# A change to a kernel

A Trainium2 kernel in raw Bass. Each change is traced through the code before it is run; then its result is given, and at the end why.

## The inputs

From the reference program:

~~~python
kernel_name = 'mk_vit_tower_postln_d1_tok_img768_r4_138674'
~~~

The reference program's inputs, by name, type and shape:

~~~text
x: float32 [8, 3, 512, 192]
L0_tok_freq_bands: float32 [6]
L0_tok_W: float32 [192, 6912]
L0_attn_w_qkv: float32 [576, 192]
L0_attn_b_qkv: float32 [576]
L0_attn_w_proj: float32 [192, 192]
L0_attn_b_proj: float32 [192]
L0_ffn_gate_w: float32 [8, 192]
L0_ffn_w13: float32 [8, 1024, 192]
L0_ffn_w2: float32 [8, 192, 512]
L0_ffn_norm_w: float32 [8, 192]
~~~

## The kernel

This version passes the check below. Parts that the changes do not touch are left out, as marked.

~~~python
from contextlib import ExitStack
import concourse.bass as bass
from concourse import mybir
F32 = mybir.dt.float32
F32R = mybir.dt.float32r
U32 = mybir.dt.uint32
ALU = mybir.AluOpType
ACT = mybir.ActivationFunctionType
AX = mybir.AxisListType
P = 128
BATCHES = 8
SEQ = 512
TILES = SEQ // P
TOKENS = BATCHES * SEQ
D = 192
HALF = D // 2
VALUES = 3 * D
BANDS = 6
XCHUNKS = 5
# ... lines 20 to 26 stand in the diff
SLOTS = E * CAP
ROW = D + 1
NOWHERE = 1 << 20
ROUND = 12582912.0
TWO_PI = 6.283185
# ... lines 32 to 42 stand in the diff
def place(i, u):
    if isinstance(i, int) and i == 0:
        return (1 + u) % 2, (1 + u) // 2
    return (u + 1) % 2, UNITS // 2 * i + (1 - TAIL_UNITS + u) // 2
def first_a(i):
# ... lines 48 to 56 stand in the diff
    with ExitStack() as keep:
        sb = lambda name, shape: keep.enter_context(nc.sbuf_tensor(name, shape, F32))
# ... lines 59 to 70 stand in the diff
        sem = lambda name: ctx.enter_context(nc.semaphore(name))
        wk = sb("wk", [P, KTILES, D])
        fb = sb("fb", [P, 9])
        xt = sb("xt", [P, XCHUNKS, SEQ])
        turn = sb("turn", [P, RING_T, SEQ])
        frac = sb("frac", [P, RING_T, SEQ])
# ... lines 77 to 94 stand in the diff
        mv = sb("mv", [P, TILES, 2])
        rstd = sb("rstd", [P, TILES])
        h1 = sb("h1", [P, TILES, D])
# ... lines 98 to 101 left out
        gw = sb("gw", [HALF, 2, E])
        lg = sb("lg", [P, TILES, E])
# ... lines 104 to 107 left out
        both = sb("both", [P, TILES, E])
# ... lines 109 to 117 left out
        pair = [ps(f"pair{j}", [P, 2, 512]) for j in range(2)]
        psO = ps("psO", [P, 512])
        psM = ps("psM", [P, 512])
        loaded = sem("loaded")
# ... lines 122 to 126 left out
        preset = sem("preset")
        turn_in, frac_in = sem("turn_in"), sem("frac_in")
        sine_arg, cosine_arg = sem("sine_arg"), sem("cosine_arg")
        feat_in, feat_free = sem("feat_in"), sem("feat_free")
# ... lines 131 to 138 stand in the diff
        h1_in, h1_saved, z_free = sem("h1_in"), sem("h1_saved"), sem("z_free")
        ss_in, rz_in = sem("ss_in"), sem("rz_in")
        picks_in, z_in = sem("picks_in"), sem("z_in")
        scattered = sem("scattered")
        norm_step, tail_step = sem("norm_step"), sem("tail_step")
# ... lines 144 to 151 stand in the diff
            return pair[p]
        def has_left(eng, i, u):
            p, n = place(i, u)
            eng.wait_ge(left[p], n + 2)
        @block.sync
        def _(sp):
            per = KTILES // WPIECES
            sp.dma_start(xt[:, 0, :], x[0, :, 0, :]).then_inc(x_in[0], 16)
            for j in range(WPIECES):
                sp.dma_start(wk[:, j * per:(j + 1) * per, :], wtok[:, j * per:(j + 1) * per, :]).then_inc(wk_in[j], 16)
# ... lines 162 to 168 stand in the diff
            rows = buf.rearrange("(p s) d -> p (s d)", p=P)
            n = 20 * ROW
            for j in range(SLOTS // P // 20):
                sp.dma_start(rows[:, j * n:(j + 1) * n],
                             pr[:, :, :, :].rearrange("p a b s -> p (a b s)")[:, 0:n]).then_inc(filled, 16)
            rows = ybuf.rearrange("(p s) d -> p (s d)", p=P)
            n = QUADS * SEQ
            for j in range(8):
                sp.dma_start(rows[:, j * n:(j + 1) * n],
                             osb[:, :, :].rearrange("p q s -> p (q s)")).then_inc(filled, 16)
            def load_x(bt):
                for c in range(XCHUNKS):
                    last = min(6 * (c + 1), ANGLES)
                    sp.wait_ge(turn_in, (bt - 1) * ANGLES + last)
                    sp.wait_ge(frac_in, (bt - 1) * ANGLES + last)
                    sp.dma_start(xt[:, c, :], x[bass.ds(bt, 1), :, c, :].rearrange("a p s -> (a p) s")).then_inc(x_in[c], 16)
            def save_h1(j):
                sp.wait_ge(h1_in, j + 1)
                sp.dma_start(h1d[bass.ds(j, 1)].rearrange("a p n -> (a p) n"),
                             h1[:, :, :].rearrange("p t d -> p (t d)")).then_inc(h1_saved, 16)
# ... lines 189 to 194 left out
            sp.wait_ge(h1_saved, (BATCHES + 1) * 16)
        @block.vector
        def _(dve):
            def band(a):
                return (a // BANDS, a % BANDS) if a < 4 * BANDS else (4, BANDS + a - 4 * BANDS)
            def turns(bt, a):
# ... lines 201 to 205 left out
                nc.vector.tensor_scalar(turn[:, a % RING_T, :], xt[:, c, :], fb[:, f:f + 1], ROUND,
                                        ALU.mult, ALU.add).then_inc(turn_in, 1)
            def angle(bt, a):
                if a == 0:
                    turns(bt, 0)
                s = a % RING_T
                dve.wait_ge(turn_in, bt * ANGLES + a + 1)
                dve.wait_ge(frac_in, bt * ANGLES + a + 1)
                nc.vector.scalar_tensor_tensor(out=frac[:, s, :], in0=turn[:, s, :], scalar=ROUND,
                                               in1=frac[:, s, :], op0=ALU.subtract,
                                               op1=ALU.subtract).then_inc(sine_arg, 1)
                if a + 1 < ANGLES:
                    turns(bt, a + 1)
# ... lines 219 to 227 stand in the diff
                nc.vector.stream_shuffle(den[:, :], osb[:, q, :], [16 + m % 16 for m in range(32)]).then_inc(norm_step, 1)
# ... lines 229 to 235 stand in the diff
                steps = [0]
                def step(ins):
                    steps[0] += 1
# ... lines 239 to 241 left out
                p = filled_up(dve, i, u0)
                dve.wait_ge(hres_in, j + 1)
                nc.vector.tensor_tensor(r[:, :, :], p[:, :, :].rearrange("p b (t n) -> p (b t) n", n=256)[:, :, 0:D],
                                        hres[:, :, :], ALU.add).then_inc(left[place(i, u0)[0]], 1)
# ... lines 246 to 249 left out
                dve.sem_inc(alone, 1)
# ... lines 251 to 253 left out
                for a in T_ANGLES[0]:
                    ahead(a)
                dve.wait_ge(rstd_in, j + 1)
                dve.wait_ge(h1_saved, j * 16 + 16)
                for t in range(TILES):
# ... lines 259 to 265 stand in the diff
                dve.wait_ge(z_free, j + 1)
                for t in range(TILES):
                    nc.vector.tensor_scalar(z[:, t, :, 0:D], h1[:, t, :].unsqueeze(1).to_broadcast([P, TOPK, D]),
                                            rz[:, t:t + 1], 2.0, ALU.mult, ALU.mult)
                step(nc.vector.tensor_scalar(z[:, :, :, D].bitcast(U32),
                                             dst[:, :].rearrange("p (t k) -> p t k", k=TOPK), 0.0, None, ALU.add))
                after_step()
                step(nc.vector.tensor_scalar(dst[:, :], dst[:, :], float(SEQ * TOPK), None, ALU.add))
                p = filled_up(dve, i, u0 + 2)
                nc.vector.tensor_copy(lg[:, :, :], p[:, 0, 0:TILES * E].rearrange("p (t e) -> p t e", e=E)
                                      ).then_inc(left[place(i, u0 + 2)[0]], 1)
                has_left(dve, i, u0 + 2)
                dve.sem_inc(alone, 1)
# ... lines 279 to 281 left out
                dve.sem_inc(alone, 1)
# ... lines 283 to 299 left out
                dve.sem_inc(picks_in, 1)
# ... lines 301 to 303 left out
                nc.vector.tensor_copy(posx[:, :, :], p[:, 0, 0:TILES * E].rearrange("p (t e) -> p t e", e=E)
                                      ).then_inc(left[place(i, u0 + 3)[0]], 1)
# ... lines 306 to 317 left out
                step(nc.vector.tensor_tensor(sidx_f[:, :], pos[:, :], base[:, :], ALU.add))
                after_step()
                step(nc.vector.tensor_tensor(sidx[:, :], sidx_f[:, :], far[:, :], ALU.add))
                after_step()
                dve.sem_inc(z_in, 1)
                for a in T_ANGLES[3]:
                    ahead(a)
                assert steps[0] == TAIL_STEPS, steps[0]
            def attention(i, bt, has_tail=True):
# ... lines 327 to 357 stand in the diff
                    w = first_a(i) + u
                    p = filled_up(dve, i, w)
                    nc.vector.tensor_reduce(mx[:, t:t + 2, hd], p[:, :, :], AX.X, ALU.max
                                            ).then_inc(left[place(i, w)[0]], 1)
# ... lines 362 to 368 stand in the diff
            nc.vector.memset(osb[:, :, :], 0.0).then_inc(fills, 1)
            dve.wait_ge(fills, 2)
            nc.vector.memset(pr[:, :, :, :].rearrange("p a b s -> p (a b s)")[:, 0:20 * ROW]
# ... lines 372 to 403 stand in the diff
            attention(BATCHES - 1, None)
            normalise(BATCHES - 1, QUADS - 1)
            tail(BATCHES - 1, BATCHES - 1, UNITS - 1, None)
        @block.scalar
        def _(act):
            def product(bt, a):
# ... lines 410 to 414 left out
                nc.scalar.activation(frac[:, a % RING_T, :], xt[:, c, :], ACT.Copy,
                                     scale=fb[:, f:f + 1]).then_inc(frac_in, 1)
            def features(bt, a):
                s = a % RING_T
                act.wait_ge(sine_arg, bt * ANGLES + a + 1)
                act.wait_ge(feat_free, bt * KTILES + 2 * a + 1)
                nc.scalar.activation(feat[:, 2 * a % RING_F, :], frac[:, s, :], ACT.Sin,
                                     scale=-TWO_PI).then_inc(feat_in, 1)
                act.wait_ge(cosine_arg, bt * ANGLES + a + 1)
                act.wait_ge(feat_free, bt * KTILES + 2 * a + 2)
                nc.scalar.activation(feat[:, (2 * a + 1) % RING_F, :], turn[:, s, :], ACT.Sin,
                                     bias=cst[:, C_HPI:C_HPI + 1], scale=-TWO_PI).then_inc(feat_in, 1)
                if a + RING_T < ANGLES:
                    product(bt, a + RING_T)
            def embedding_leaves(bt):
# ... lines 430 to 434 left out
                nc.scalar.activation(h[:, :, :], tokacc[:, :, 0:D], ACT.Copy).then_inc(h_in, 1)
            def tail(j, bt):
                ahead = lambda a: bt is not None and a + 2 < ANGLES and features(bt, a + 2)
                for a in T_ANGLES[0]:
                    ahead(a)
                act.wait_ge(h1_in, j + 1)
                act.wait_ge(z_free, j + 1)
                for t in range(TILES):
                    last = nc.scalar.activation(z[:, t, 0, 0:D], h1[:, t, :], ACT.Square, accum_out=ss[:, t:t + 1])
                last.then_inc(ss_in, 1)
                for gap in T_ANGLES[1:]:
                    for a in gap:
# ... lines 447 to 476 stand in the diff
                        ahead(a)
# ... lines 478 to 484 stand in the diff
                    nc.scalar.activation(osb[:, q, :], psO[:, :], ACT.Copy).then_inc(osb_in, 1)
                ub = first_b(i, bt is not None)
                for n in range(NPV):
                    act.wait_ge(pr_free, i * NPV + n + 1)
                    for j in range(2):
                        u = ub + 2 * n + j
                        p = filled_up(act, i, u)
                        nc.scalar.activation(pr[:, n % 2, 2 * j:2 * j + 2, :], p[:, :, :], ACT.Exp,
                                             scale=HD ** -0.5).then_inc(left[place(i, u)[0]], 1)
                    if n % TILES == 0 and n > 0:
                        leave(n // TILES - 1)
                leave(QUADS - 1)
            act.dma_start(fb[:, :], fband).then_inc(fband_in, 16)
            act.dma_start(cst[:, :], consts).then_inc(const_in, 16)
            act.wait_ge(fband_in, 16)
            for a in range(RING_T):
                product(0, a)
# ... lines 502 to 510 stand in the diff
            attention(BATCHES - 1, None)
            tail(BATCHES - 1, None)
        @block.tensor
        def _(pe):
# ... lines 515 to 526 left out
            def pair_free(i, u):
                p, n = place(i, u)
                pe.wait_ge(left[p], n + 1)
                return pair[p]
            def transposes(src, p):
# ... lines 532 to 535 left out
                last.then_inc(full, 1)
            def tail(j, i, u0, bt):
                angle = lambda a: bt is not None and embed(bt, a)
                pe.wait_ge(onorm_in, j * QUADS + QUADS)
                p = pair_free(i, u0)
# ... lines 541 to 547 stand in the diff
                    angle(a)
                pe.wait_ge(h1_in, j + 1)
                transposes(h1, pair_free(i, u0 + 1))
                for a in T_ANGLES[1]:
                    angle(a)
                has_left(pe, i, u0 + 1)
# ... lines 554 to 560 stand in the diff
                    angle(a)
                pe.wait_ge(picks_in, j + 1)
                p = pair_free(i, u0 + 3)
                nc.tensor.matmul(p[:, 0, 0:TILES * E], cst[:, C_UP:C_UP + P],
                                 both[:, :, :].rearrange("p t e -> p (t e)"), start=True, stop=False)
                nc.tensor.matmul(p[:, 0, 0:TILES * E], cst[:, C_ONE:C_ONE + P],
                                 run[:, 0:TILES, :].rearrange("p t e -> p (t e)"), start=False, stop=True).then_inc(full, 1)
                for a in T_ANGLES[3]:
# ... lines 569 to 602 stand in the diff
                        angle(a)
                has_left(pe, i, first_a(i) + A_UNITS - 1)
                for t in range(TILES):
                    last = nc.tensor.matmul(psM[HALF:P, t * P:(t + 1) * P], mx[:, t, :], ident, start=True, stop=True)
                last.then_inc(mrow_full, 1)
                if bt is not None:
                    pe.wait_ge(h_in, bt + 1)
                    transposes(h, pair_free(i, first_a(i) + A_UNITS))
                pe.wait_ge(mrow_in, i + 1)
                ub = first_b(i, bt is not None)
                def weigh(n):
                    q, t = n // TILES, n % TILES
                    has_left(pe, i, ub + 2 * n)
                    has_left(pe, i, ub + 2 * n + 1)
                    if t == 0 and not (isinstance(i, int) and i * QUADS + q == 0):
                        pe.wait_ge(osb_in, i * QUADS + q)
                    for j in range(4):
                        last = nc.tensor.matmul(psO[32 * j:32 * j + 32, :], v[:, t, 4 * q + j, :], pr[:, n % 2, j, :],
                                                start=(t == 0), stop=(t == TILES - 1))
# ... lines 622 to 634 stand in the diff
                weigh(NPV - 1)
            pe.sem_inc(feat_free, RING_F)
# ... lines 637 to 645 stand in the diff
            attention(0, 1, has_tail=False)
            with pe.Fori(1, BATCHES - 1) as i:
                has_left(pe, i - 1, UNITS - B_UNITS - 1)
                attention(i, i + 1)
            has_left(pe, BATCHES - 2, UNITS - B_UNITS - 1)
# ... lines 651 to 653 left out
        def _(pool):
            nhalf = cst[:, C_NHALF:C_NHALF + TILES]
            def keep_h(i):
                pool.wait_ge(h_in, i + 1)
                pool.sem_inc(alone, 1)
                nc.gpsimd.tensor_copy(hres[:, :, :], h[:, :, :]).then_inc(hres_in, 1)
            def tail(j):
                pool.wait_ge(var_in, j + 1)
                pool.sem_inc(alone, 1)
                nc.gpsimd.tensor_scalar(rstd[:, :], mv[:, :, 1], 1e-5, None, ALU.add).then_inc(pool_step, 1)
# ... lines 664 to 666 left out
                pool.sem_inc(alone, 1)
                nc.gpsimd.tensor_scalar(rz[:, :], ss[:, :], 4.0 / D, 1e-6, ALU.mult, ALU.add).then_inc(pool_step, 1)
                pool.wait_ge(pool_step, j * POOL_STEPS + 2)
                nc.gpsimd.tensor_tensor(rz[:, :], rz[:, :], nhalf, ALU.pow).then_inc(rz_in, 1)
            def scatter(j):
                pool.wait_ge(z_in, j + 1)
                pool.sem_inc(alone, 1)
# ... lines 674 to 681 left out
                pool.sem_inc(z_free, 1)
            pool.sem_inc(z_free, 1)
# ... lines 684 to 692 left out
def experts(nc, nw, w13, w2, buf, ybuf, h1d, cst, h1_all, cw, gap_all, kept_all):
    NG, GS = 5, 2 * P
    CH = HID // P
    PG = 2 * NG
    NT = BATCHES * TILES
    with ExitStack() as ctx:
        sb = lambda name, shape, dt=F32: ctx.enter_context(nc.sbuf_tensor(name, shape, dt))
        ps = lambda name, shape: ctx.enter_context(nc.psum_tensor(name, shape, F32))
        sem = lambda name: ctx.enter_context(nc.semaphore(name))
# ... lines 702 to 742 left out
        def _(sp):
            def weights(ep, p):
                if not (isinstance(ep, int) and ep == 0):
                    sp.wait_ge(wl_in, 3 * (2 * ep + p) - 3)
                sp.dma_start(w13r[p][:, :, :], w13[bass.ds(2 * ep + p, 1)].rearrange("a p k n -> (a p) k n")).then_inc(w_in[p], 16)
                sp.dma_start(w2r[p][:, :, :], w2[bass.ds(2 * ep + p, 1)].rearrange("a p k n -> (a p) k n")).then_inc(w_in[p], 16)
            def rows(ep, m):
                if m >= NG or not (isinstance(ep, int) and ep == 0):
                    sp.wait_ge(y_out[(m + 1) % 2], 32 * (NG * ep + (m - NG) // 2 + 1))
# ... lines 752 to 754 left out
            def pair(ep, first=False):
                for m in range(PG):
# ... lines 757 to 759 left out
                    if first and m == 4:
                        sp.dma_start(h1_all[:, :, :].rearrange("p (i t) d -> p i (t d)", t=TILES),
                                     h1d.rearrange("i p n -> p i n")).then_inc(h1_got, 16)
            sp.dma_start(nws[:, :, :], nw).then_inc(nw_in, 16)
# ... lines 764 to 769 left out
        def _(pe):
# ... lines 771 to 778 left out
            def hidden(ep, m):
# ... lines 780 to 783 left out
                for c in range(CH):
                    pe.wait_ge(g_free, (ep * PG + m) * CH + c + 1)
                    for j in range(2):
                        cols = slice(j * HID + c * P, j * HID + (c + 1) * P)
                        terms = [(w, zz, k) for w, zz in ((w13h, zh), (w13l, zh), (w13h, zl)) for k in range(2)]
# ... lines 789 to 792 left out
            def output(ep, m):
# ... lines 794 to 796 left out
                for s in range(2):
                    terms = [(a, w, c) for c in range(CH) for a, w in ((ah, w2h), (ah, w2l), (al, w2h))]
# ... lines 799 to 802 left out
            def pair(ep, more, first=False):
# ... lines 804 to 823 left out
        def _(act):
            def split(ep, p, x):
                raw, hi, _, scale = pieces(p, (nwp, nwq)[p])[x]
# ... lines 827 to 831 left out
                nc.scalar.activation(hi, raw, ACT.Copy, scale=scale).then_inc(wh_in, 1)
            def group(ep, m):
# ... lines 834 to 836 left out
                nc.scalar.activation(zh[m % 2][:, :, :], psT[m % 2][0:HALF, :, :], ACT.Copy).then_inc(zh_in, 1)
            def high(ep, m, c):
# ... lines 839 to 841 left out
                nc.scalar.activation(ah[m % 2][:, c, :], av[:, c, :], ACT.Copy).then_inc(ah_in, 1)
            def leave(ep, m):
# ... lines 844 to 846 left out
                nc.scalar.activation(ysb[m % 2][:, :, :], psY[m % 2][:, :, 0:D], ACT.Copy).then_inc(y_in, 1)
            def pair(ep, more, first=False):
# ... lines 849 to 867 left out
            act.sem_inc(y_in, 2)
            nc.scalar.activation(second[:, :], gap_all[:, :], ACT.Exp).then_inc(exp_in, 1)
# ... lines 870 to 878 left out
        def _(dve):
# ... lines 880 to 885 left out
            def split(ep, p, x):
                if x == 0:
                    scale_of(ep, p)
                raw, hi, lo, scale = pieces(p, (nwp, nwq)[p])[x]
                dve.wait_ge(wh_in, (2 * ep + p) * 3 + x + 1)
                nc.vector.scalar_tensor_tensor(out=lo, in0=raw, scalar=scale, in1=hi.bitcast(F32), op0=ALU.mult,
                                               op1=ALU.subtract).then_inc(wl_in, 1)
            def group(ep, m):
                dve.wait_ge(zh_in, ep * PG + m + 1)
                nc.vector.tensor_tensor(zl[m % 2][:, :, :], psT[m % 2][0:HALF, :, :], zh[m % 2][:, :, :].bitcast(F32),
                                        ALU.subtract).then_inc(zl_in, 1)
            def low(ep, m, c):
                dve.wait_ge(ah_in, (ep * PG + m) * CH + c + 1)
                nc.vector.tensor_tensor(al[m % 2][:, c, :], av[:, c, :], ah[m % 2][:, c, :].bitcast(F32),
                                        ALU.subtract).then_inc(al_in, 1)
            def pair(ep, more):
                for m in range(PG):
# ... lines 903 to 905 left out
                    for c in range(CH):
# ... lines 907 to 910 left out
                        nc.vector.tensor_tensor(av[:, c, :], sg[:, c, :], psG[c][:, 1, :], ALU.mult).then_inc(av_in, 1)
                        dve.wait_ge(av_in, n + 1)
                        dve.sem_inc(g_free, 1)
# ... lines 914 to 919 left out
            dve.sem_inc(g_free, CH)
            dve.sem_inc(al_in, 1)
            dve.sem_inc(zl_in, 2)
# ... lines 923 to 945 left out
        def _(pool):
            def write(ep, m):
                pool.wait_ge(y_in, ep * PG + m + 3)
                pool.sem_inc(scaled, 1)
# ... lines 950 to 963 left out
            for s in range(2):
                pool.wait_ge(y_out[s], 32 * NG * E // 2)
def combine(nc, ybuf, out, cst, h1_all, cw):
    with ExitStack() as ctx:
        sb = lambda name, shape, dt=F32: ctx.enter_context(nc.sbuf_tensor(name, shape, dt))
        sem = lambda name: ctx.enter_context(nc.semaphore(name))
# ... lines 970 to 983 left out
        def _(sp):
            for b in range(BATCHES):
                sp.dma_start(f[:, b, :, :, :].rearrange("p t k d -> p t (k d)"),
                             ybuf.rearrange("(b t p k) d -> b p t (k d)", t=TILES, p=P, k=TOPK)[b]).then_inc(got[b], 16)
            for b in range(BATCHES):
                sp.wait_ge(res_in, b + 1)
                sp.dma_start(out[b].rearrange("(t p) d -> p t d", p=P), res[:, b, :, :]).then_inc(written, 16)
            sp.wait_ge(written, BATCHES * 16)
        @block.vector
        def _(dve):
            def normal(b):
                dve.wait_ge(rstd_in, b + 1)
                nc.vector.scalar_tensor_tensor(out=shift[:, b, :], in0=mv[:, b, :, 0], scalar=-1.0,
                                               in1=rstd[:, b, :], op0=ALU.mult, op1=ALU.mult).then_inc(shift_in, 1)
# ... lines 998 to 1023 left out
        def _(pool):
            for b in range(BATCHES):
                pool.wait_ge(var_in, b + 1)
                nc.gpsimd.tensor_scalar(rstd[:, b, :], mv[:, b, :, 1], 1e-5, None, ALU.add).then_inc(pool_step, 1)
# ... lines 1028 to 1031 left out
        def _(act):
            for b in range(BATCHES):
                act.wait_ge(shift_in, b + 1)
                for t in range(TILES):
                    last = nc.scalar.activation(res[:, b, t, :], r[:, b, t, :], ACT.Identity,
                                                scale=rstd[:, b, t:t + 1], bias=shift[:, b, t:t + 1])
                last.then_inc(res_in, 1)
def _layout(x, L0_tok_freq_bands, L0_tok_W, L0_attn_w_qkv, L0_attn_b_qkv, L0_attn_w_proj, L0_attn_b_proj,
# ... lines 1040 to 1053 left out
    for n in range(ANGLES):
        for s in range(2):
# ... lines 1056 to 1058 left out
            else:
                m = n - 4 * BANDS
                wk[2 * n + s, :64] = w[4 * P:, s, 2 * m]
# ... lines 1062 to 1071 stand in the diff
    pw[:, :, :HD] = wp.T.reshape(QUADS, 4, HD, D)
    pw[0, 0, HD] = bp
    a["wproj"] = np.ascontiguousarray(pw.reshape(QUADS, P, D).transpose(1, 0, 2))
    a["gate"] = np.ascontiguousarray(np.asarray(L0_ffn_gate_w).T.reshape(2, HALF, E).transpose(1, 0, 2))
# ... lines 1076 to 1087 stand in the diff
    a["consts"] = c
    return a
def kernel(**inputs):
# ... lines 1091 to 1099 left out
    build(nc, out=out, **aps)
    r = _run(nc, [{f"in_{n}": a for n, a in laid.items()}], core_ids=[0])
    return r.results[0]["out_0_dram"]
~~~

## The check

Each version is built for the chip and then run in the instruction-level simulator with its race detector on. The run must end, and the outputs must be finite and agree with the reference within bounds. A version can fail by a data race, a semaphore race, a deadlock, NaN or inf, wrong values, a read of memory that it has not written, or a refusal by the build. The simulator fills memory that was never written with NaN and refuses most reads of bytes that still belong to an earlier tile.

## Change 1, to the kernel above

~~~diff
--- before.py
+++ after.py
@@ -20,7 +20,7 @@
 ANGLES = 4 * BANDS + BANDS // 2
 KTILES = 2 * ANGLES
 HEADS, HD = 12, 16
-GROUPS = 4
+GROUPS = 6
 QUADS = 3
 E, TOPK, HID = 8, 2, 512
 CAP = 1280
@@ -32,11 +32,13 @@
 HALF_PI = 1.5707963
 RING_F, RING_T = 6, 3
 WPIECES = 9
-P_UNITS, TAIL_UNITS, A_UNITS, B_UNITS = 5, 4, 24, 24
+P_UNITS, TAIL_UNITS, A_UNITS, B_UNITS = 9, 4, 24, 24
+QS, KS = 3, 6
 UNITS = P_UNITS + TAIL_UNITS + A_UNITS + 1 + B_UNITS
 NPV = QUADS * TILES
-T_ANGLES = [[0, 1], [2], [3], []]
-A_FIRST = 4
+P_ANGLES = {5: [0], 8: [1]}
+T_ANGLES = [[2], [3], [4], []]
+A_FIRST = 5
 def a_angles(u):
     n = ANGLES - A_FIRST
     return [A_FIRST + k for k in range(u * n // A_UNITS, (u + 1) * n // A_UNITS)]
@@ -48,9 +50,9 @@
     return P_UNITS + (0 if isinstance(i, int) and i == 0 else TAIL_UNITS)
 def first_b(i, more):
     return first_a(i) + A_UNITS + (1 if more else 0)
-C_ID, C_UP, C_ONE, C_IOTA, C_SEL, C_HPI, C_NHALF, C_DST = 0, 128, 256, 384, 392, 393, 394, 398
-C_ALL = 406
-def build(nc, x, fband, wtok, wqkv, wproj, gate, nw, w13, w2, consts, out):
+C_ID, C_UP, C_ONE, C_IOTA, C_MASK, C_HPI, C_NHALF, C_DST = 0, 128, 256, 384, 392, 394, 395, 399
+C_ALL = 407
+def build(nc, x, fband, wtok, wqkv, wproj, gate, nw, w13, w2, consts, spread, out):
     buf = nc.dram_tensor("slot_rows", (SLOTS, ROW), F32).ap()
     ybuf = nc.dram_tensor("pick_out", (TOKENS * TOPK, D), F32).ap()
     h1d = nc.dram_tensor("h1_rows", (BATCHES, P, TILES * D), F32).ap()
@@ -59,12 +61,12 @@
         cst = sb("cst", [P, C_ALL])
         gap_all = sb("gap_all", [P, BATCHES * TILES])
         kept_all = sb("kept_all", [P, BATCHES * TILES * TOPK])
-        tok_attention(nc, x, fband, wtok, wqkv, wproj, gate, consts, buf, ybuf, h1d, cst, gap_all, kept_all)
+        tok_attention(nc, x, fband, wtok, wqkv, wproj, gate, consts, spread, buf, ybuf, h1d, cst, gap_all, kept_all)
         h1_all = sb("h1_all", [P, BATCHES * TILES, D])
         cw = sb("cw", [P, BATCHES * TILES, TOPK])
         experts(nc, nw, w13, w2, buf, ybuf, h1d, cst, h1_all, cw, gap_all, kept_all)
         combine(nc, ybuf, out, cst, h1_all, cw)
-def tok_attention(nc, x, fband, wtok, wqkv, wproj, gate, consts, buf, ybuf, h1d, cst, gap_all, kept_all):
+def tok_attention(nc, x, fband, wtok, wqkv, wproj, gate, consts, spread, buf, ybuf, h1d, cst, gap_all, kept_all):
     with ExitStack() as ctx:
         sb = lambda name, shape, dt=F32: ctx.enter_context(nc.sbuf_tensor(name, shape, dt))
         ps = lambda name, shape: ctx.enter_context(nc.psum_tensor(name, shape, F32))
@@ -77,18 +79,21 @@
         feat = sb("feat", [P, RING_F, SEQ])
         h = sb("h", [P, TILES, D])
         hres = sb("hres", [P, TILES, D])
-        hT = sb("hT", [P, 2, SEQ])
-        wqk = sb("wqk", [P, 2, 2 * GROUPS * HALF + D])
-        qh = sb("qh", [P, GROUPS, SEQ], F32R)
-        ql = sb("ql", [P, GROUPS, SEQ], F32R)
-        kh = sb("kh", [HALF, 2, SEQ], F32R)
+        hTh = sb("hTh", [P, 2, SEQ], F32R)
+        hTl = sb("hTl", [HALF, 2, SEQ], F32R)
+        h1T = sb("h1T", [HALF, 2, SEQ])
+        wqh = sb("wqh", [HALF + 1, 2, 3 * D], F32R)
+        wql = sb("wql", [HALF + 1, 2, 3 * D], F32R)
+        spr = sb("spr", [HALF, 2, 3, 2, HALF], F32R)
+        high = sb("high", [HALF, 2, 2, SEQ], F32R)
+        low = sb("low", [HALF, 2, 2, SEQ], F32R)
+        qx = sb("qx", [P, GROUPS, SEQ], F32R)
         kx = sb("kx", [P, HEADS, SEQ], F32R)
         v = sb("v", [P, TILES, HEADS, 32])
         mx = sb("mx", [P, TILES, 32])
         pr = sb("pr", [P, 2, 4, SEQ])
         osb = sb("osb", [P, QUADS, SEQ])
         den = sb("den", [P, SEQ])
-        onorm = sb("onorm", [P, QUADS, SEQ])
         wp = sb("wp", [P, QUADS, D])
         r = sb("r", [P, TILES, D])
         stats = sb("stats", [P, TILES, 6])
@@ -131,8 +136,9 @@
         h_in, hres_in = sem("h_in"), sem("hres_in")
         full = sem("full")
         left = [sem(f"left{j}") for j in range(2)]
-        qh_in, kh_in, kh_free = sem("qh_in"), sem("kh_in"), sem("kh_free")
-        mrow_full, mrow_in = sem("mrow_full"), sem("mrow_in")
+        parts_in = sem("parts_in")
+        high_in, kx_in, hTh_in = sem("high_in"), sem("kx_in"), sem("hTh_in")
+        mrow_full, mrow_in, mrest_in = sem("mrow_full"), sem("mrow_in"), sem("mrest_in")
         pr_free = sem("pr_free")
         osb_in, onorm_in = sem("osb_in"), sem("onorm_in")
         var_in, rstd_in = sem("var_in"), sem("rstd_in")
@@ -144,8 +150,13 @@
         pool_step = sem("pool_step")
         alone = sem("alone")
         NORM_STEPS, TAIL_STEPS, POOL_STEPS = 2 * QUADS, 30, 2
+        PRESETS = 1 + HEADS + 1
         ident = cst[:, C_ID:C_ID + P]
+        wq_raw = z[0:HALF + 1, :, :, :].rearrange("p t k d -> p (t k d)")[:, 0:6 * D].rearrange("p (h n) -> p h n", h=2)
+        spread_raw = [b[0:HALF, :, :].rearrange("p t d -> p (t d)")[:, 0:6 * HALF] for b in (r, h1)]
         block = ctx.enter_context(nc.Block())
+        def heads(u, s):
+            return kx[0:HALF, 4 * u:4 * u + 4, :].rearrange("p (g s) n -> p g s n", s=2)[:, :, s, :]
         def filled_up(eng, i, u):
             p, n = place(i, u)
             eng.wait_ge(full, 2 * n + p + 1)
@@ -162,7 +173,9 @@
                 if j % 2 == 0 and j // 2 + 1 < XCHUNKS:
                     c = j // 2 + 1
                     sp.dma_start(xt[:, c, :], x[0, :, c, :]).then_inc(x_in[c], 16)
-            sp.dma_start(wqk[0:HALF + 1, :, :], wqkv).then_inc(loaded, 16)
+            sp.dma_start(wq_raw, wqkv).then_inc(loaded, 16)
+            for w in range(2):
+                sp.dma_start(spread_raw[w], spread[:, w * 6 * HALF:(w + 1) * 6 * HALF]).then_inc(loaded, 16)
             sp.dma_start(wp[:, :, :], wproj).then_inc(loaded, 16)
             sp.dma_start(gw[:, :, :], gate).then_inc(loaded, 16)
             sp.wait_ge(fills, 3)
@@ -219,9 +232,11 @@
                 dve.wait_ge(sine_arg, bt * ANGLES + a + 1)
                 nc.vector.tensor_scalar(turn[:, s, :].bitcast(U32), frac[:, s, :].bitcast(U32), 0x7FFFFFFF, None,
                                         ALU.bitwise_and).then_inc(cosine_arg, 1)
-            def transposed(i, u):
-                p = filled_up(dve, i, u)
-                nc.vector.tensor_copy(hT[0:HALF, :, :], p[0:HALF, :, :]).then_inc(left[place(i, u)[0]], 1)
+            def transposed(bt, p, pl):
+                nc.vector.tensor_copy(hTh[0:HALF, :, :], p[0:HALF, :, :]).then_inc(hTh_in, 1)
+                dve.wait_ge(hTh_in, bt + 1)
+                nc.vector.tensor_tensor(hTl[:, :, :], p[0:HALF, :, :], hTh[0:HALF, :, :].bitcast(F32),
+                                        ALU.subtract).then_inc(left[pl], 1)
             def normalise(i, q):
                 dve.wait_ge(osb_in, i * QUADS + q + 1)
                 dve.sem_inc(alone, 1)
@@ -229,7 +244,7 @@
                 dve.wait_ge(norm_step, i * NORM_STEPS + 2 * q + 1)
                 nc.vector.reciprocal(den[:, :], den[:, :]).then_inc(norm_step, 1)
                 dve.wait_ge(norm_step, i * NORM_STEPS + 2 * q + 2)
-                nc.vector.tensor_tensor(onorm[:, q, :], osb[:, q, :], den[:, :], ALU.mult).then_inc(onorm_in, 1)
+                nc.vector.tensor_tensor(osb[:, q, :], osb[:, q, :], den[:, :], ALU.mult).then_inc(onorm_in, 1)
                 dve.wait_ge(onorm_in, i * QUADS + q + 1)
             def tail(j, i, u0, bt):
                 ahead = lambda a: bt is not None and a + 2 < ANGLES and angle(bt, a + 2)
@@ -259,7 +274,8 @@
                     last = nc.vector.tensor_scalar(h1[:, t, :], r[:, t, :], mv[:, t, 0:1], rstd[:, t:t + 1],
                                                    ALU.subtract, ALU.mult)
                 last.then_inc(h1_in, 1)
-                transposed(i, u0 + 1)
+                p = filled_up(dve, i, u0 + 1)
+                nc.vector.tensor_copy(h1T[:, :, :], p[0:HALF, :, :]).then_inc(left[place(i, u0 + 1)[0]], 1)
                 for a in T_ANGLES[1]:
                     ahead(a)
                 dve.wait_ge(rz_in, j + 1)
@@ -327,31 +343,30 @@
                 ahead = lambda a: bt is not None and a + 2 < ANGLES and angle(bt, a + 2)
                 if has_tail:
                     normalise(i - 1, QUADS - 1)
-                for u in range(2):
-                    p = filled_up(dve, i, u)
-                    dve.wait_ge(qh_in, i * 2 + u + 1)
-                    nc.vector.tensor_tensor(ql[0:HALF, 2 * u:2 * u + 2, :], p[0:HALF, :, :],
-                                            qh[0:HALF, 2 * u:2 * u + 2, :].bitcast(F32),
-                                            ALU.subtract).then_inc(left[place(i, u)[0]], 1)
-                for u in range(2):
-                    p = filled_up(dve, i, 2 + u)
-                    dve.wait_ge(kh_in, i * 2 + u + 1)
-                    for g in range(2):
-                        for j in range(3):
-                            rows = slice(32 * j, 32 * j + 32)
-                            last = nc.vector.scalar_tensor_tensor(
-                                out=kx[rows, 3 * (2 * u + g) + j, :], in0=kh[rows, g, :].bitcast(F32),
-                                scalar=cst[rows, C_SEL:C_SEL + 1], in1=p[rows, g, :], op0=ALU.mult, op1=ALU.add)
-                    last.then_inc(left[place(i, 2 + u)[0]], 1)
-                    has_left(dve, i, 2 + u)
-                    dve.sem_inc(kh_free, 1)
                 if bt is not None:
                     angle(bt, 0)
                     angle(bt, 1)
+                for w in range(2):
+                    p = filled_up(dve, i, w)
+                    dve.wait_ge(high_in, i * 2 + w + 1)
+                    nc.vector.tensor_tensor(low[:, w, :, :], p[0:HALF, :, :], high[:, w, :, :].bitcast(F32),
+                                            ALU.subtract).then_inc(left[place(i, w)[0]], 1)
+                for u in range(QS, P_UNITS):
+                    if u < KS and u % 2:
+                        p = filled_up(dve, i, u)
+                        nc.vector.tensor_copy(qx[0:HALF, 2 * (u - QS):2 * (u - QS) + 2, :], p[0:HALF, :, :]
+                                              ).then_inc(left[place(i, u)[0]], 1)
+                    if u >= KS:
+                        p = filled_up(dve, i, u)
+                        dve.wait_ge(kx_in, i * 3 + u - KS + 1)
+                        nc.vector.tensor_scalar(heads(u - KS, 1), p[0:HALF, :, :], cst[0:HALF, C_MASK + 1:C_MASK + 2],
+                                                None, ALU.mult).then_inc(left[place(i, u)[0]], 1)
+                    for a in P_ANGLES.get(u, []):
+                        ahead(a)
                 if has_tail:
                     tail(i - 1, i, P_UNITS, bt)
                 else:
-                    for a in range(A_FIRST):
+                    for a in [a for gap in T_ANGLES for a in gap]:
                         ahead(a)
                 for u in range(A_UNITS):
                     hd, t = u // 2, 2 * (u % 2)
@@ -362,7 +377,12 @@
                     for a in a_angles(u):
                         ahead(a)
                 if bt is not None:
-                    transposed(i, first_a(i) + A_UNITS)
+                    u = first_a(i) + A_UNITS
+                    transposed(bt, filled_up(dve, i, u), place(i, u)[0])
+                dve.wait_ge(mrow_full, i + 1)
+                nc.vector.tensor_scalar(qx[HALF:P, 2:GROUPS, :],
+                                        psM[HALF:P, :].unsqueeze(1).to_broadcast([P - HALF, GROUPS - 2, SEQ]),
+                                        -1.0, None, ALU.mult).then_inc(mrest_in, 1)
                 for q in range(QUADS - 1):
                     normalise(i, q)
             nc.vector.memset(pr[:, :, :, :], 0.0).then_inc(fills, 1)
@@ -372,32 +392,28 @@
                              .rearrange("p (s d) -> p s d", d=ROW)[:, :, D].bitcast(U32), NOWHERE).then_inc(fills, 1)
             dve.sem_inc(left[0], 1)
             dve.sem_inc(left[1], 1)
-            dve.sem_inc(kh_free, 1)
             dve.sem_inc(h1_saved, 16)
             dve.wait_ge(fband_in, 16)
             for a in range(ANGLES):
                 angle(0, a)
-                if a == 3:
-                    nc.vector.memset(ql[:, :, :].bitcast(F32), 0.0)
-                    nc.vector.memset(kx[:, :, :].bitcast(F32), 0.0).then_inc(preset, 1)
                 if a == 6:
-                    nc.vector.memset(hT[HALF:P, :, :], 1.0)
                     nc.vector.memset(v[:, :, :, :], 1.0)
                     nc.vector.memset(run[:, 0, :], 0.0)
                     nc.vector.memset(mx[:, :, :], 0.0).then_inc(preset, 1)
                 if a >= 8 and a < 8 + HEADS:
                     if a == 8:
-                        dve.wait_ge(preset, 2)
                         dve.wait_ge(const_in, 16)
+                        nc.vector.tensor_copy(hTh[HALF:P, 0, :], cst[HALF:P, C_ONE:C_ONE + 1].to_broadcast([P - HALF, SEQ]))
                         nc.vector.tensor_copy(dst[:, :], cst[:, C_DST:C_DST + TILES * TOPK])
                     hd = a - 8
                     nc.vector.tensor_copy(kx[HALF:P, hd, :],
                                           cst[HALF:P, C_ID + HALF + hd:C_ID + HALF + hd + 1].to_broadcast([P - HALF, SEQ])
                                           ).then_inc(preset, 1)
-            dve.wait_ge(preset, 2 + HEADS)
-            p = pair[0]
+            dve.wait_ge(parts_in, 1)
+            nc.vector.tensor_tensor(wql[:, :, :], wq_raw, wqh[:, :, :].bitcast(F32), ALU.subtract).then_inc(preset, 1)
+            dve.wait_ge(preset, PRESETS)
             dve.wait_ge(full, 1)
-            nc.vector.tensor_copy(hT[0:HALF, :, :], p[0:HALF, :, :]).then_inc(left[0], 1)
+            transposed(0, pair[0], 0)
             attention(0, 1, has_tail=False)
             with dve.Fori(1, BATCHES - 1) as i:
                 attention(i, i + 1)
@@ -447,30 +463,37 @@
                         ahead(a)
             def attention(i, bt, has_tail=True):
                 ahead = lambda a: bt is not None and a + 2 < ANGLES and features(bt, a + 2)
-                for u in range(2):
-                    p = filled_up(act, i, u)
-                    nc.scalar.activation(qh[0:HALF, 2 * u:2 * u + 2, :], p[0:HALF, :, :], ACT.Copy).then_inc(qh_in, 1)
-                for u in range(2):
-                    p = filled_up(act, i, 2 + u)
-                    act.wait_ge(kh_free, i * 2 + u + 1)
-                    nc.scalar.activation(kh[:, :, :], p[0:HALF, :, :], ACT.Copy).then_inc(kh_in, 1)
                 if bt is not None:
                     for a in range(RING_T):
                         product(bt, a)
-                p = filled_up(act, i, 4)
+                    features(bt, 0)
+                for w in range(2):
+                    p = filled_up(act, i, w)
+                    nc.scalar.activation(high[:, w, :, :], p[0:HALF, :, :], ACT.Copy).then_inc(high_in, 1)
+                p = filled_up(act, i, 2)
                 nc.scalar.activation(v[:, 0:2, :, 0:HD],
                                      p[:, 0, :].rearrange("p (t n) -> p t n", n=256)[:, :, 0:D]
                                      .rearrange("p t (h d) -> p t h d", d=HD), ACT.Copy)
                 nc.scalar.activation(v[:, 2:4, :, 0:HD],
                                      p[:, 1, :].rearrange("p (t n) -> p t n", n=256)[:, :, 0:D]
-                                     .rearrange("p t (h d) -> p t h d", d=HD), ACT.Copy).then_inc(left[place(i, 4)[0]], 1)
+                                     .rearrange("p t (h d) -> p t h d", d=HD), ACT.Copy).then_inc(left[place(i, 2)[0]], 1)
                 if bt is not None:
-                    features(bt, 0)
                     features(bt, 1)
+                for u in range(QS, P_UNITS):
+                    if u < KS and u % 2 == 0:
+                        p = filled_up(act, i, u)
+                        nc.scalar.activation(qx[0:HALF, 2 * (u - QS):2 * (u - QS) + 2, :], p[0:HALF, :, :], ACT.Copy
+                                             ).then_inc(left[place(i, u)[0]], 1)
+                    if u >= KS:
+                        p = filled_up(act, i, u)
+                        nc.scalar.activation(heads(u - KS, 0), p[0:HALF, :, :], ACT.Copy,
+                                             scale=cst[0:HALF, C_MASK:C_MASK + 1]).then_inc(kx_in, 1)
+                    for a in P_ANGLES.get(u, []):
+                        ahead(a)
                 if has_tail:
                     tail(i - 1, bt)
                 else:
-                    for a in range(A_FIRST):
+                    for a in [a for gap in T_ANGLES for a in gap]:
                         ahead(a)
                 for u in range(A_UNITS):
                     for a in a_angles(u):
@@ -478,7 +501,7 @@
                 if bt is not None:
                     embedding_leaves(bt)
                 act.wait_ge(mrow_full, i + 1)
-                nc.scalar.activation(qh[HALF:P, :, :], psM[HALF:P, :].unsqueeze(1).to_broadcast([P - HALF, GROUPS, SEQ]),
+                nc.scalar.activation(qx[HALF:P, 0:2, :], psM[HALF:P, :].unsqueeze(1).to_broadcast([P - HALF, 2, SEQ]),
                                      ACT.Copy, scale=-1.0).then_inc(mrow_in, 1)
                 def leave(q):
                     act.wait_ge(pr_free, i * NPV + TILES * (q + 1) + 2)
@@ -502,9 +525,15 @@
             act.wait_ge(const_in, 16)
             for a in range(ANGLES):
                 features(0, a)
+                if a == 12:
+                    act.wait_ge(loaded, 16 * 5)
+                    nc.scalar.activation(wqh[:, :, :], wq_raw, ACT.Copy).then_inc(parts_in, 1)
+                    for w in range(2):
+                        nc.scalar.activation(spr[:, w, :, :, :].rearrange("p j h n -> p (j h n)"), spread_raw[w],
+                                             ACT.Copy).then_inc(parts_in, 1)
             embedding_leaves(0)
             act.wait_ge(filled, 16 * 12)
-            act.wait_ge(preset, 2 + HEADS)
+            act.wait_ge(preset, PRESETS)
             attention(0, 1, has_tail=False)
             with act.Fori(1, BATCHES - 1) as i:
                 attention(i, i + 1)
@@ -541,7 +570,7 @@
                 for t in range(TILES):
                     for q in range(QUADS):
                         last = nc.tensor.matmul(p[:, t // 2, (t % 2) * 256:(t % 2) * 256 + D],
-                                                onorm[:, q, t * P:(t + 1) * P], wp[:, q, :],
+                                                osb[:, q, t * P:(t + 1) * P], wp[:, q, :],
                                                 start=(q == 0), stop=(q == QUADS - 1))
                 last.then_inc(full, 1)
                 for a in T_ANGLES[0]:
@@ -554,7 +583,7 @@
                 p = pair_free(i, u0 + 2)
                 for t in range(TILES):
                     for k in range(2):
-                        last = nc.tensor.matmul(p[:, 0, t * E:(t + 1) * E], hT[0:HALF, k, t * P:(t + 1) * P], gw[:, k, :],
+                        last = nc.tensor.matmul(p[:, 0, t * E:(t + 1) * E], h1T[:, k, t * P:(t + 1) * P], gw[:, k, :],
                                                 start=(k == 0), stop=(k == 1))
                 last.then_inc(full, 1)
                 for a in T_ANGLES[2]:
@@ -569,34 +598,48 @@
                     angle(a)
             def attention(i, bt, has_tail=True):
                 angle = lambda a: bt is not None and embed(bt, a)
-                for u in range(4):
+                terms = [(w, hh, k) for w, hh in ((wqh, hTh), (wql, hTh), (wqh, hTl)) for k in range(2)]
+                rows_of = lambda hh, k: slice(0, HALF + 1 if k == 0 and hh is hTh else HALF)
+                for w in range(2):
+                    p = pair_free(i, w)
+                    for g in range(2):
+                        cols = slice(w * D + g * HALF, w * D + (g + 1) * HALF)
+                        for n, (ww, hh, k) in enumerate(terms):
+                            last = nc.tensor.matmul(p[0:HALF, g, :], ww[rows_of(hh, k), k, cols], hh[rows_of(hh, k), k, :],
+                                                    start=(n == 0), stop=(n == 5))
+                    last.then_inc(full, 1)
+                p = pair_free(i, 2)
+                for t in range(TILES):
+                    for n, (ww, hh, k) in enumerate(terms):
+                        last = nc.tensor.matmul(p[:, t // 2, (t % 2) * 256:(t % 2) * 256 + D],
+                                                hh[rows_of(hh, k), k, t * P:(t + 1) * P],
+                                                ww[rows_of(hh, k), k, 2 * D:3 * D], start=(n == 0), stop=(n == 5))
+                last.then_inc(full, 1)
+                for u in range(QS, P_UNITS):
+                    w, first = (0, QS) if u < KS else (1, KS)
+                    has_left(pe, i, w)
                     p = pair_free(i, u)
-                    for g in range(2):
-                        cols = slice((2 * u + g) * HALF, (2 * u + g + 1) * HALF)
-                        nc.tensor.matmul(p[0:HALF, g, :], wqk[0:HALF + 1, 0, cols], hT[0:HALF + 1, 0, :], start=True, stop=False)
-                        last = nc.tensor.matmul(p[0:HALF, g, :], wqk[0:HALF, 1, cols], hT[0:HALF, 1, :],
+                    for s in range(2):
+                        g = 2 * (u - first) + s
+                        nc.tensor.matmul(p[0:HALF, s, :], spr[:, w, g % 3, 0, :], high[:, w, g // 3, :],
+                                         start=True, stop=False)
+                        last = nc.tensor.matmul(p[0:HALF, s, :], spr[:, w, g % 3, 1, :], low[:, w, g // 3, :],
                                                 start=False, stop=True)
                     last.then_inc(full, 1)
-                vcols = slice(2 * GROUPS * HALF, 2 * GROUPS * HALF + D)
-                p = pair_free(i, 4)
-                for t in range(TILES):
-                    rows = slice(t * P, (t + 1) * P)
-                    o = p[:, t // 2, (t % 2) * 256:(t % 2) * 256 + D]
-                    nc.tensor.matmul(o, hT[0:HALF + 1, 0, rows], wqk[0:HALF + 1, 0, vcols], start=True, stop=False)
-                    last = nc.tensor.matmul(o, hT[0:HALF, 1, rows], wqk[0:HALF, 1, vcols], start=False, stop=True)
-                last.then_inc(full, 1)
+                    for a in P_ANGLES.get(u, []):
+                        angle(a)
                 if has_tail:
                     tail(i - 1, i, P_UNITS, bt)
                 else:
-                    for a in range(A_FIRST):
+                    for a in [a for gap in T_ANGLES for a in gap]:
                         angle(a)
-                has_left(pe, i, 2)
-                has_left(pe, i, 3)
+                has_left(pe, i, P_UNITS - 2)
+                has_left(pe, i, P_UNITS - 1)
                 for u in range(A_UNITS):
                     hd, t = u // 2, 2 * (u % 2)
                     p = pair_free(i, first_a(i) + u)
                     for s in range(2):
-                        last = nc.tensor.matmul(p[:, s, :], qh[0:HALF, hd // 3, (t + s) * P:(t + s + 1) * P],
+                        last = nc.tensor.matmul(p[:, s, :], qx[0:HALF, hd // 2, (t + s) * P:(t + s + 1) * P],
                                                 kx[0:HALF, hd, :], start=True, stop=True)
                     last.then_inc(full, 1)
                     for a in a_angles(u):
@@ -622,13 +665,14 @@
                     last.then_inc(pr_free, 1)
                 for n in range(NPV):
                     t = n % TILES
+                    if n == TILES:
+                        pe.wait_ge(mrest_in, i + 1)
                     for s in range(2):
                         p = pair_free(i, ub + 2 * n + s)
                         for m in range(2):
                             hd = 4 * (n // TILES) + 2 * s + m
-                            keys = kx[:, hd, t * P:(t + 1) * P]
-                            nc.tensor.matmul(p[:, m, :], keys, qh[:, hd // 3, :], start=True, stop=False)
-                            last = nc.tensor.matmul(p[:, m, :], keys, ql[:, hd // 3, :], start=False, stop=True)
+                            last = nc.tensor.matmul(p[:, m, :], kx[:, hd, t * P:(t + 1) * P], qx[:, hd // 2, :],
+                                                    start=True, stop=True)
                         last.then_inc(full, 1)
                     if n:
                         weigh(n - 1)
@@ -637,9 +681,10 @@
             pe.sem_inc(pr_free, 2)
             for a in range(ANGLES):
                 embed(0, a)
-            pe.wait_ge(loaded, 16 * 3)
+            pe.wait_ge(loaded, 16 * 5)
+            pe.wait_ge(parts_in, 3)
             pe.wait_ge(const_in, 16)
-            pe.wait_ge(preset, 2 + HEADS)
+            pe.wait_ge(preset, PRESETS)
             pe.wait_ge(h_in, 1)
             transposes(h, pair[0])
             pe.wait_ge(left[0], 2)
@@ -1062,10 +1107,8 @@
                 wk[2 * n + s, 64:] = w[4 * P:, s, 2 * m + 1]
     a["wtok"] = np.ascontiguousarray(wk.transpose(1, 0, 2))
     wq, bq = np.asarray(L0_attn_w_qkv), np.asarray(L0_attn_b_qkv)
-    cols = [np.repeat(np.arange(HEADS * HD).reshape(HEADS, 1, HD) + s * D, 2, axis=1).ravel() for s in range(2)]
-    cols = np.concatenate(cols + [np.arange(D) + 2 * D])
-    wt = np.zeros((HALF + 1, 2, len(cols)), wq.dtype)
-    wt[:HALF, 0], wt[:HALF, 1], wt[HALF, 0] = wq[cols, :HALF].T, wq[cols, HALF:].T, bq[cols]
+    wt = np.zeros((HALF + 1, 2, 3 * D), wq.dtype)
+    wt[:HALF, 0], wt[:HALF, 1], wt[HALF, 0] = wq[:, :HALF].T, wq[:, HALF:].T, bq
     a["wqkv"] = wt
     wp, bp = np.asarray(L0_attn_w_proj), np.asarray(L0_attn_b_proj)
     pw = np.zeros((QUADS, 4, 32, D), wp.dtype)
@@ -1076,12 +1119,20 @@
     a["nw"] = np.ascontiguousarray(np.asarray(L0_ffn_norm_w).T.reshape(2, HALF, E).transpose(1, 0, 2))
     a["w13"] = np.ascontiguousarray(np.asarray(L0_ffn_w13).transpose(0, 2, 1).reshape(E, 2, HALF, 2 * HID).transpose(0, 2, 1, 3))
     a["w2"] = np.ascontiguousarray(np.asarray(L0_ffn_w2).transpose(0, 2, 1).reshape(E, HID // P, P, D).transpose(0, 2, 1, 3))
+    sp = np.zeros((HALF, 2, 3, 2, 2, 3, HD), np.float32)
+    for j in range(3):
+        for s in range(2):
+            for d in range(HD):
+                for part in range(3):
+                    sp[(2 * j + s) * HD + d, 0, j, int(part == 2), s, part, d] = 1.0
+                    sp[(2 * j + s) * HD + d, 1, j, int(part == 1), s, part, d] = 1.0
+    a["spread"] = sp.reshape(HALF, 12 * HALF)
     c = np.zeros((P, C_ALL), np.float32)
     c[:, C_ID:C_ID + P] = np.eye(P)
     c[:, C_UP:C_UP + P] = np.triu(np.ones((P, P)), 1)
     c[:, C_ONE:C_ONE + P] = 1.0
     c[:, C_IOTA:C_IOTA + E] = np.arange(E)
-    c[:, C_SEL] = np.where(np.arange(P) % 32 < HD, 0.0, -1.0)
+    c[:HALF // 2, C_MASK], c[HALF // 2:, C_MASK + 1] = 1.0, 1.0
     c[:, C_NHALF:C_NHALF + TILES] = -0.5
     c[:, C_HPI] = HALF_PI
     c[:, C_DST:C_DST + TILES * TOPK] = 2 * np.arange(P)[:, None] + np.array([2 * P * t + k for t in range(TILES) for k in range(TOPK)])
~~~

### Trace

1. The hunks in order.
 - Constants: GROUPS 6, P_UNITS 9, QS/KS 3/6, `P_ANGLES`, new `T_ANGLES`, A_FIRST 5. UNITS becomes 62.
 - `cst`: C_SEL gives way to the two-column C_MASK; later columns shift and C_ALL is 407. A `spread` input is added.
 - Buffers: hT, wqk, qh, ql, kh and onorm go; hTh, hTl, h1T, wqh, wql, spr, high, low and qx come.
 - Semaphores: parts_in, high_in, kx_in, hTh_in and mrest_in are added; qh_in, kh_in and kh_free go. PRESETS is 14.
 - Staging views `wq_raw` (in z) and `spread_raw` (in r, h1); `loaded` gets five DMAs.
 - DVE: split `transposed`, in-place normalise, h1T, low, half of qx and kx, and a psM read into qx groups 2..5.
 - ACT: high, v, the other half of qx and kx, a psM read into groups 0..1, and the weight parts.
 - PE: six-term QKV, spread matmuls, one-matmul scores, a wait on mrest_in.
 - Host layout: unrepeated wqkv, `spread`, masks.

2. Unit numbering. For i=0, u=0 gives pair 1, n=0, `full` >= 2; the opening transposes are pair 0, n=0. The last unit of i=0 is 9+24+1+24-1 = 57: pair 0, n=29. For i=1, u=0 gives pair 1, n = 31 + (-3)//2 = 29, which follows unit 56 (pair 1, n=28). A middle unit, i=1, u=37, has n=31+17=48 on pair 0. The last batch has 61 units, and its final tail starts at UNITS-1 = 61. `has_left(pe, i - 1, 37)` at i=1 gives n=17, pair 0; the true unit of batch 0 is 33, pair 0, n=17. The numbering closes.

3. Can `left[p]` be met by the wrong engine's increment? Units 0, 1, 3, 5, 6, 7, 8 release from DVE and 2, 4 from ACT. PE refills a pair only after `pe.wait_ge(left[p], n + 1)`, so two increments of one pair are never outstanding together. This closes.

4. Startup. `loaded` receives wqkv, two spread pieces, wproj and gate: 5*16 = 80, the value both ACT and PE wait for. wq_raw needs 6*192 = 1152 of z's 4*2*193 = 1544 words; spread pieces need 576 of 768. The sizes rest on z's `[t, k, 0:D]` and `D` indices. ACT reads them after `loaded`, DVE's wql after parts_in 1. ACT's first later z write follows `preset` 14, which contains wql; r and h1 are written by DVE after `full`, and PE waited for parts_in 3. `preset` counts mx 1 + 12 heads + wql 1 = 14. ACT issues parts_in before waiting for preset, so there is no cycle.

5. Is everything read also written? hTh rows 96..127 of half 0 come from C_ONE; PE reads row 96 only where `k == 0 and hh is hTh`. wqh row 96 is the bias in half 0. The removed kx memset: ACT writes heads with s=0 and DVE heads with s=1 over rows 0..95, with masks giving zeros; rows 96..127 come from the identity column. qx rows 0..95 are filled by units 3..5 and rows 96..127 by the two psM reads. No unwritten byte remains.

6. Values. Group g uses `g % 3` and `g // 3`, so heads 6*(g//3)+2*(g%3)+s = 2g+s; g=5 gives heads 10 and 11. Query parts are high, high, low; key parts high, low, high, so a score is qh·kh + qh·kl + ql·kh. Rows 0..47 belong to s=0, which the mask matches, and `heads(u, s)` gives 4u+2g+s. The dropped low-by-low term is tiny. Values close.

7. Orders on the new buffers. PE reads high/low after `has_left(pe, i, w)`; that increment comes from DVE, which waited for high_in. A reads qx and kx after units 7 and 8 have left, cumulative over both pairs. kx: DVE waits kx_in before its own read of p, so the pair's banks are read in turn. hTh: DVE waits hTh_in before the subtract, and rewriting waits for a much later PE unit. In-place osb: PE reads it in tail(i-1), and ACT's `leave` of batch i runs after later B units. These close.

8. Angle order: features 0 and 1 explicit, P_ANGLES give 2 and 3, T_ANGLES 4 to 6, A from 7. Features 3 (ACT, u=8) needs feat_free from embed 0, which PE issues at u=5. DVE's angle 3 at u=8 needs product 3, queued inside features(bt, 0). No ring stalls for ever.

9. Space. Removed per partition: 4096+7680+8192+8192+4096+6144 = 38400 B. Added: 3*4096 + 3*4608 + 2*8192 + 12288 + 4 = 54788 B. The printed remainder (wk 41472, kx 24576, pr 16384, feat 12288, xt 10240 and the rest) is about 155.1 KB, so the total is near 209900 B. The Trainium skill gives about 208 KiB = 212992 B usable. Roughly 3 KB is left for the small index tiles, some of whose declarations are left out; they appear to be tens to hundreds of bytes each. It probably fits.

10. psM. PE ends `last.then_inc(mrow_full, 1)`. ACT does `act.wait_ge(mrow_full, i + 1)` and reads `psM[HALF:P, :]`. DVE now does `dve.wait_ge(mrow_full, i + 1)` and also reads `psM[HALF:P, :]`. psM is one bank of 512 fp32, and partitions 96..127 are one quadrant. Does anything order the two reads? ACT's increment is mrow_in and only PE waits for it; DVE's is mrest_in, also only PE. Neither waits for the other.

11. Do earlier waits separate them by chance? With bt set, DVE first runs `transposed`, which needs PE's transposes, which need h_in from ACT just before ACT's read. That only delays DVE; it does not wait for ACT's read. With bt None (batch 7) both engines go from the same mrow_full = 8 straight to the read: ACT streams 2*512 elements, DVE 4*512, so they overlap. The destination groups are disjoint and PE waits for both, so the data dependencies are fine; the conflict is the bank itself.

12. Does read against read matter? The Trainium skill's PSUM page says two engines on one bank and quadrant at once raise PSUM_COLLISION, reads against reads included, and colliding readers mostly get wrong data. Elsewhere in the printed code, ACT and DVE reads of one bank are chained (high_in, kx_in, zh_in). Whether the detector flags a pure read pair is the remaining uncertainty.

13. Weighing: units, presets, layout, ring order and values close; space is tight but plausible. The one unordered pair is ACT and DVE on psM[96:128] after mrow_full, met on every batch and overlapping in the last. The forecast is a PSUM bank conflict there, with a pass if the check ignores two reads.

Verdict before the run: it fails with a data race (chance of passing: 50 in 100).

### Result

The version failed with a data race.

~~~text
PsumBankConflict: PSUM bank conflict (core 0): DVE READ(psM) and the earlier Activation READ(psM) both use PSUM bank 7, partitions 96-127, and nothing orders them: the earlier instruction is Activation instruction #178 and engine DVE is only synchronized with Activation instructions through #177.
Prior Instruction I-2134 : ACT Activation wait:S[mrow_full]>=1 out=[dt.float32r@qx_set+294912:[[3072, 32], [1, 1024]]] in=[dt.float32@psM_set+49152:[[512, 32], [0, 2], [1, 512]], 0, -1, 0] func=ActivationFunctionType.Copy  update:S[mrow_in]++1
Current Instruction I-660 : DVE TensorScalarPtr wait:S[mrow_full]>=1 out=[dt.float32r@qx_set+295936:[[3072, 32], [1, 2048]]] in=[dt.float32@psM_set+49152:[[512, 32], [0, 4], [1, 512]], -1] op0=AluOpType.mult reverse0=False op1=AluOpType.bypass reverse1=False apply_transpose=False is_tensor_scalar_addr=False is_scalar_tensor_tensor=False is_tensor_tensor_scan=False negate_second_output=False  update:S[mrest_in]++1
~~~

## Trying a fix

Step 10 found it: Activation #178 (`mrow_in`, groups 0..1) and the DVE read (`mrest_in`, groups 2..5) both pass on `mrow_full` 1 and read psM in bank 7, partitions 96-127. DVE has to wait for the Activation read's own increment, `mrow_in`.

~~~diff
--- before.py
+++ after.py
@@ -380,5 +380,5 @@
                     u = first_a(i) + A_UNITS
                     transposed(bt, filled_up(dve, i, u), place(i, u)[0])
-                dve.wait_ge(mrow_full, i + 1)
+                dve.wait_ge(mrow_in, i + 1)
                 nc.vector.tensor_scalar(qx[HALF:P, 2:GROUPS, :],
                                         psM[HALF:P, :].unsqueeze(1).to_broadcast([P - HALF, GROUPS - 2, SEQ]),
~~~

`mrow_in` rises once per batch when the Activation read completes, and that read already follows `mrow_full`, so DVE is ordered after both PE and Activation. Activation waits for nothing that DVE does later, so no cycle appears, and `mrest_in` still holds PE before the next psM write. The space total is unchanged. A fault that this early stop hid, in later batches or among left-out lines, is the remaining risk. Chance of passing: 82 in 100.

The patched version passed the check.

The run confirms the order: the conflict is gone and no second fault showed; the patched version was not run on a chip. It cures the fault and gives up only the overlap of the two psM reads. "has to wait" is too strong: Activation could wait for `mrest_in` instead. "Activation waits for nothing that DVE does later" holds only up to its psM read; its later score units wait for PE, which waits for `mrest_in`.

## Why change 1 failed

The deciding rule is on the Trainium skill's PSUM page: two engines that access one bank and quadrant at once collide, reads against reads included, and colliding readers mostly get wrong data. Before the change ACT alone read psM, into every group of `qh`, so no second reader needed an order. On hardware, by that page, the fault would show whenever the reads overlap (not run).

The trace in hindsight. Steps 10 and 11 decided it and hold; the detour through `transposed` orders DVE only after an earlier ACT copy, likely the one in `embedding_leaves`.

Step 1 is wrong on one point that does not affect the verdict: rows 0..95 of `qx` are not split in halves, since DVE fills groups 0, 1, 4 and 5 (units 3 and 5) and ACT only groups 2 and 3 (unit 4), as step 3's list of units implies.

The doubt in step 12, whether the detector flags two reads, is settled: it does. Step 9's space total rested on left-out declarations; the version built and ran, so it fits. The patched version shares all other changed lines, so its pass agrees with the closures of steps 2 to 8.

To carry over. When two engines access one PSUM bank and quadrant, even if both only read, check that a chain of waits orders the two accesses, in either direction. A shared wait on the producer and disjoint destinations do not order them.
